# A change to a kernel

A Trainium2 kernel in Tile for eight cores. Each change is traced through the code before it is run; then its result is given, and at the end why.

## The inputs

From the reference program:

~~~python
kernel_name = 'mk_decoder_preln_d1_seqx_r4_fae1e5'
~~~

The reference program's inputs, by name, type and shape, before any split over the cores:

~~~text
x: bfloat16 [2, 1024, 256]
ctx_768: bfloat16 [2, 154, 192]
L0_attn_Wq: bfloat16 [256, 256]
L0_attn_bq: bfloat16 [256]
L0_attn_Wk: bfloat16 [256, 256]
L0_attn_bk: bfloat16 [256]
L0_attn_Wv: bfloat16 [256, 256]
L0_attn_bv: bfloat16 [256]
L0_attn_Wo: bfloat16 [256, 256]
L0_attn_bo: bfloat16 [256]
L0_xattn_w_q: bfloat16 [256, 1024]
L0_xattn_w_k: bfloat16 [192, 1024]
L0_xattn_w_v: bfloat16 [192, 1024]
L0_xattn_w_o: bfloat16 [1024, 256]
L0_xattn_b_o: bfloat16 [256]
L0_ffn_w_router: bfloat16 [16, 256]
L0_ffn_gate_up_proj: bfloat16 [16, 256, 1024]
L0_ffn_down_proj: bfloat16 [16, 512, 256]
L0_ffn_w_gate: bfloat16 [512, 256]
L0_ffn_w_up: bfloat16 [512, 256]
L0_ffn_w_down: bfloat16 [256, 512]
~~~

## The kernel

This version passes the check below.

~~~python
import concourse.bass as bass
import concourse.tile as tile
from concourse import mybir
from concourse.libnrt import PhysicalAddress, logical_to_physical_core_id
from concourse.kernels.custom_comms.operand import get_peer_info
ACT = mybir.ActivationFunctionType
ALU = mybir.AluOpType
AX = mybir.AxisListType
F32, F16, BF = mybir.dt.float32, mybir.dt.float16, mybir.dt.bfloat16
C = 64
def input_shard_spec():
    return {"x": ("core_a", None, None), "ctx_768": ("core_a", None, None)}
def kernel(tc, ins, outs):
    nc = tc.nc
    from contextlib import ExitStack
    with ExitStack() as es:
        body(nc, tc, ins, outs[0], es)
def body(nc, tc, ins, out, es):
    V, S, G, T, SP = nc.vector, nc.scalar, nc.gpsimd, nc.tensor, nc.sync
    cst = es.enter_context(tc.sbuf_pool(name="cst", bufs=1))
    wk = es.enter_context(tc.sbuf_pool(name="wk", bufs=2))
    ps = es.enter_context(tc.psum_pool(name="ps", bufs=2))
    front_cm = tc.sbuf_pool(name="front", bufs=1)
    front = front_cm.__enter__()
    NE_ = 8
    n_ = [0]
    def sb(shape, dt, name):
        return cst.tile(shape, dt, name=name)
    def fr(shape, dt, name):
        return front.tile(shape, dt, name=name)
    def tmp(shape, dt, tag, bufs=2):
        n_[0] += 1
        return wk.tile(shape, dt, name=f"{tag}_{n_[0]}", tag=tag, bufs=bufs)
    def ftmp(shape, dt, tag, bufs=2):
        n_[0] += 1
        return front.tile(shape, dt, name=f"{tag}_{n_[0]}", tag=tag, bufs=bufs)
    def psS(shape=(128, 1024), dt=F32):
        n_[0] += 1
        return ps.tile(list(shape), dt, name=f"S{n_[0]}", tag="S", bufs=2)
    def psM(shape=(128, 512), dt=F32):
        n_[0] += 1
        return ps.tile(list(shape), dt, name=f"M{n_[0]}", tag="M", bufs=2)
    def psA(shape=(128, 512), dt=F32):
        n_[0] += 1
        return ps.tile(list(shape), dt, name=f"A{n_[0]}", tag="A", bufs=2)
    x = ins["x"][0]
    x_all = fr([128, 8, 256], BF, "x_all")
    xq = fr([128, 2, 256], BF, "xq")
    xqv = x.rearrange("(t p j) d -> j p t d", p=128, j=4)
    def load_x(i, n):
        SP.dma_start(out=x_all[:, i:i + n, :], in_=x[128 * i:128 * (i + n)].rearrange("(t p) d -> p t d", p=128))
    def loadw(name, rows, cols, nm, al=None):
        k = rows // 128
        w = (al or sb)([128, k, cols], BF, nm)
        SP.dma_start(out=w[:], in_=ins[name].rearrange("(k p) n -> p k n", p=128))
        return w
    jv = S.partition_id() % 4
    load_x(0, 1)
    S.dma_start(out=xq[:, 0, :], in_=xqv[bass.ds(jv, 1), :, 0, :].rearrange("a p d -> (a p) d"))
    load_x(1, 2)
    Wq_ = loadw("L0_attn_Wq", 256, 256, "Wq_", fr)
    S.dma_start(out=xq[:, 1, :], in_=xqv[bass.ds(jv, 1), :, 1, :].rearrange("a p d -> (a p) d"))
    bq = fr([128, 2], BF, "bq")
    SP.dma_start(out=bq[:], in_=ins["L0_attn_bq"].rearrange("(t p) -> p t", p=128), allow_slow_non_contiguous=True)
    Wk_ = loadw("L0_attn_Wk", 256, 256, "Wk_", fr)
    Wv_ = loadw("L0_attn_Wv", 256, 256, "Wv_", fr)
    load_x(3, 1)
    bv = fr([128, 2], BF, "bv")
    SP.dma_start(out=bv[:], in_=ins["L0_attn_bv"].rearrange("(t p) -> p t", p=128), allow_slow_non_contiguous=True)
    ctx = ins["ctx_768"][0]
    cx0 = fr([128, 192], BF, "cx0")
    cx1 = fr([128, 192], BF, "cx1")
    SP.dma_start(out=cx0[:], in_=ctx[0:128, :])
    SP.dma_start(out=cx1[0:26, :], in_=ctx[128:154, :])
    wk2 = fr([128, 2, 1024], BF, "wk2")
    wv2 = fr([128, 2, 1024], BF, "wv2")
    def load_w2(w, nm):
        SP.dma_start(out=w[:, 0, :], in_=ins[nm][0:128, :])
        SP.dma_start(out=w[0:64, 1, :], in_=ins[nm][128:192, :])
    load_x(4, 2)
    load_x(6, 2)
    load_w2(wk2, "L0_xattn_w_k")
    load_w2(wv2, "L0_xattn_w_v")
    def ones_select(shape, dt, name, sels):
        t = sb(shape, dt, name)
        G.memset(t[:], 1.0)
        for pat, base, cm, op in sels:
            G.affine_select(out=t[:], in_=t[:], pattern=pat, compare_op=op, fill=0.0, base=base, channel_multiplier=cm)
        return t
    idh = ones_select([128, 128], F16, "idh", [([[1, 128]], 0, -1, ALU.is_equal)])
    mhalf = sb([128, 2], F32, "mhalf")
    G.memset(mhalf[:], -0.5)
    epst = sb([128, 1], F32, "epst")
    V.memset(epst[:], 1e-5)
    S.preload_act_table_set("natural_log_exp_and_others")
    wz = fr([128, 512], BF, "wz")
    V.memset(wz[:], 0.0)
    zs = psS([128, 512])
    for _ in range(12):
        T.matmul(zs[:], lhsT=wz[:, 0:128], rhs=wz[:], start=True, stop=True)
    idb = ones_select([128, 128], BF, "idb", [([[1, 128]], 0, -1, ALU.is_equal)])
    hm = ones_select([128, 8, 32], F16, "hm", [([[-16, 8], [0, 32]], 0, 1, ALU.is_ge),
                                               ([[16, 8], [0, 32]], 15, -1, ALU.is_ge)])
    wide = sb([128, 33, 4], BF, "wide")
    G.memset(wide[:], 1.0)
    G.affine_select(out=wide[:], in_=wide[:], pattern=[[4, 33], [1, 4]], compare_op=ALU.is_ge, fill=0.0,
                    base=0, channel_multiplier=-1)
    for w in (wk2, wv2):
        G.memset(w[64:128, 1, :], 0.0)
    lastS, lastA, mark = [], [], {}
    def ln_stats(xt, mv, dep=None):
        st = tmp([128, 6], F32, "st")
        i = V.bn_stats(out=st[:], in_=xt)
        if dep is not None:
            after(i, dep)
        V.bn_aggr(out=mv, in_=st[:])
        return i
    def rstd_of(var, n, tag, act=False, dep=None):
        r = tmp([128, n], F32, tag + "r", 4)
        if act:
            l = tmp([128, n], F32, tag + "l", 4)
            i = S.activation(l[:], var, ACT.Ln, bias=epst[:])
            if dep is not None:
                after(i, dep)
            mark["rs"] = S.activation(r[:], l[:], ACT.Exp, scale=-0.5)
            return r
        v = tmp([128, n], F32, tag + "v", 4)
        V.tensor_scalar(out=v[:], in0=var, scalar1=1e-5, scalar2=None, op0=ALU.add)
        G.tensor_tensor(out=r[:], in0=v[:], in1=mhalf[:, 0:n], op=ALU.pow)
        return r
    KZ = sb([128, 8, 2, 128], F16, "KZ")
    KRf = sb([128, 1280], F16, "KRf")
    KR = KRf[:, 0:1024].rearrange("p (g a n) -> p g a n", g=4, a=2)
    V2 = sb([128, 16, 65], F16, "V2")
    VR = sb([128, 4, 4, 65], F16, "VR")
    def prep_ctx():
        cT = fr([128, 2, 154], BF, "cT")
        G.memset(cT[64:128, 1, :], 0.0)
        pt = psM([128, 2, 256], BF)
        T.transpose(pt[:, 0, 0:128], cx0[:, 0:128], idb[:])
        T.transpose(pt[0:64, 1, 0:128], cx0[:, 128:192], idb[:])
        T.transpose(pt[:, 0, 128:154], cx1[0:26, 0:128], idb[0:26, 0:26])
        T.transpose(pt[0:64, 1, 128:154], cx1[0:26, 128:192], idb[0:26, 0:26])
        V.tensor_copy(cT[:, 0, :], pt[:, 0, 0:154])
        V.tensor_copy(cT[0:64, 1, :], pt[0:64, 1, 0:154])
        cT4 = fr([128, 2, 4, 32], BF, "cT4")
        G.memset(cT4[:], 0.0)
        for i in range(4):
            G.tensor_copy(cT4[:, :, i, 0:26], cT[:, :, 128:154])
        yield
        G.memset(KZ[:], 0.0)
        G.memset(KRf[:], 0.0)
        for g in range(4):
            pk = psM([128, 2, 256])
            for mm in range(2):
                m = 2 * g + mm
                for k in range(2):
                    T.matmul(pk[:, mm, 0:154], lhsT=wk2[:, k, 128 * m:128 * m + 128], rhs=cT[:, k, :], start=k == 0, stop=k == 1)
            ks = ftmp([128, 2, 154], F16, "ks")
            S.copy(ks[:], pk[:, :, 0:154])
            for e in range(2):
                rows = slice(64 * e, 64 * e + 64)
                G.tensor_copy(KZ[rows, 2 * g:2 * g + 2, e, :], ks[rows, :, 0:128])
                b = 256 * g + 32 * e
                G.tensor_copy(KRf[rows, b:b + 384].rearrange("p (a n) -> p a n", a=2)[:, :, 0:26], ks[rows, :, 128:154])
            yield
        G.memset(VR[:], 0.0)
        G.memset(V2[:, :, 64:65], 1.0)
        for i in range(4):
            G.memset(VR[32 * i:32 * i + 26, :, i, 64:65], 1.0)
        for c in range(2):
            cs = slice(512 * c, 512 * c + 512)
            pv1 = psM([128, 512])
            for k in range(2):
                T.matmul(pv1[:], lhsT=cT[:, k, 0:128], rhs=wv2[:, k, cs], start=k == 0, stop=k == 1)
            S.copy(V2[:, 8 * c:8 * c + 8, 0:64], pv1[:].rearrange("p (h d) -> p h d", d=64))
            yield
            pv2 = psM([128, 512])
            for k in range(2):
                T.matmul(pv2[:], lhsT=cT4[:, k].rearrange("p a b -> p (a b)"), rhs=wv2[:, k, cs], start=k == 0, stop=k == 1)
            for i in range(4):
                rows = slice(32 * i, 32 * i + 32)
                (S.copy if c else V.tensor_copy)(VR[rows, 2 * c:2 * c + 2, i, 0:64],
                              pv2[rows, :].rearrange("p (g i d) -> p g i d", g=2, i=4)[:, :, i, :])
            yield
    xnT = fr([128, 2, 1024], F16, "xnT")
    xqT = fr([128, 2, 256], F16, "xqT")
    KT = fr([128, 2, 1024], F16, "KT")
    QB = fr([128, 2, 8, 256], F16, "QB")
    Va = fr([128, 8, 16, 17], F16, "Va")
    bqf = sb([128, 2], F32, "bqf")
    def after(inst, dep):
        tc.add_manual_dep(inst.ins, dep.ins.name, mybir.DependencyInfo(
            mybir.DependencyClass.NoSync, mybir.DependencyReason.DATA), reason="order")
    def xt_of(i):
        return x_all[:, i, :] if i < 8 else xq[:, i - 8, :]
    def front_stats(grp, dep=None, adep=None):
        m = tmp([128, 2, 2], F32, "mv", 5)
        for a, i in enumerate(grp):
            ln_stats(xt_of(i), m[:, a, :], dep)
        return m, rstd_of(m[:, :, 1], 2, "ln1", True, adep)
    def front_xT(i, a, mr, psf, cp):
        m, r = mr
        xn = ftmp([128, 256], F16, "xn", 4)
        V.tensor_scalar(out=xn[:], in0=xt_of(i), scalar1=m[:, a, 0:1], scalar2=r[:, a:a + 1],
                        op0=ALU.subtract, op1=ALU.mult)
        pt = psf([128, 2, 128], F16)
        for k in range(2):
            T.transpose(pt[:, k, :], xn[:, 128 * k:128 * k + 128], idh[:])
        return cp(xnT[:, :, 128 * i:128 * i + 128] if i < 8 else xqT[:, :, 128 * (i - 8):128 * (i - 7)], pt[:])
    def kproj(i, n, psf, cp=V.tensor_copy):
        pk = psf([128, 2, 128 * n])
        for t in range(2):
            for k in range(2):
                T.matmul(pk[:, t, :], lhsT=Wk_[:, k, 128 * t:128 * t + 128], rhs=xnT[:, k, 128 * i:128 * (i + n)],
                         start=k == 0, stop=k == 1)
        cp(KT[:, :, 128 * i:128 * (i + n)], pk[:])
    def qproj(qt, psf):
        pq = psf([128, 2, 128])
        qT = ftmp([128, 2, 128], F16, "qT")
        for t in range(2):
            for k in range(2):
                T.matmul(pq[:, t, :], lhsT=Wq_[:, k, 128 * t:128 * t + 128], rhs=xqT[:, k, 128 * qt:128 * qt + 128],
                         start=k == 0, stop=k == 1)
            ai = S.activation(qT[:, t, :], pq[:, t, :], ACT.Identity, bias=bqf[:, t:t + 1])
        for t in range(2):
            vi = V.tensor_tensor(out=QB[:, t, :, 128 * qt:128 * qt + 128].rearrange("p i (a b) -> p i a b", b=32),
                            in0=qT[:, t, :].rearrange("p (a b) -> p a b", b=32).unsqueeze(1).to_broadcast([128, 8, 4, 32]),
                            in1=hm[:].unsqueeze(2).to_broadcast([128, 8, 4, 32]), op=ALU.mult)
        return ai, vi
    def vproj(i, psf):
        pv_ = psf([128, 256])
        for k in range(2):
            T.matmul(pv_[:], lhsT=xnT[:, k, 128 * i:128 * i + 128], rhs=Wv_[:, k, :], start=k == 0, stop=k == 1)
        (S.copy if i >= 4 else V.tensor_copy)(Va[:, i, :, 0:16], pv_[:].rearrange("p (h d) -> p h d", h=16))
    m0 = front_stats((0, 8))
    m1 = front_stats((1, 2))
    V.tensor_copy(bqf[:], bq[:])
    front_xT(8, 1, m0, psM, S.copy)
    front_xT(0, 0, m0, psA, S.copy)
    qa, qv = qproj(0, psM)
    kproj(0, 1, psA, S.copy)
    front_xT(1, 0, m1, psA, V.tensor_copy)
    front_xT(2, 1, m1, psA, V.tensor_copy)
    m2 = front_stats((3, 9), qv, qa)
    cmask = sb([128, 32], BF, "cmask")
    after(S.copy(cmask[:], wide[:, 0:32, bass.ds(jv, 1)].rearrange("p a b -> p (a b)")), qa)
    G.memset(Va[:, :, :, 16:17], 1.0)
    def front_rest():
        kproj(1, 1, psM, S.copy)
        vproj(0, psM)
        yield
        kproj(2, 1, psM)
        front_xT(9, 1, m2, psM, V.tensor_copy)
        front_xT(3, 0, m2, psM, V.tensor_copy)
        yield
        vproj(1, psM)
        yield
        kproj(3, 1, psM)
        qproj(1, psM)
        yield
        vproj(2, psM)
        m3 = front_stats((4, 5), qv, qa)
        yield
        vproj(3, psM)
        m4 = front_stats((6, 7), qv, qa)
        yield
        front_xT(4, 0, m3, psM, V.tensor_copy)
        front_xT(5, 1, m3, psM, V.tensor_copy)
        yield
        kproj(4, 2, psM)
        front_xT(6, 0, m4, psM, V.tensor_copy)
        front_xT(7, 1, m4, psM, V.tensor_copy)
        yield
        kproj(6, 2, psM)
        yield
        for i in range(4, 8):
            vproj(i, psM)
            yield
    brow = sb([128, 2, 256], BF, "brow")
    G.memset(brow[:], 0.0)
    SP.dma_start(out=brow[0:1, 0, :], in_=ins["L0_attn_bo"].rearrange("(a n) -> a n", a=1))
    SP.dma_start(out=brow[0:1, 1, :], in_=ins["L0_xattn_b_o"].rearrange("(a n) -> a n", a=1))
    Wo_ = loadw("L0_attn_Wo", 256, 256, "Wo_")
    wq2 = loadw("L0_xattn_w_q", 256, 1024, "wq2")
    wo2 = loadw("L0_xattn_w_o", 1024, 256, "wo2")
    wrn = fr([16, 256], BF, "wrn")
    SP.dma_start(out=wrn[:], in_=ins["L0_ffn_w_router"][:, :])
    wgn = loadw("L0_ffn_w_gate", 512, 256, "wgn")
    wun = loadw("L0_ffn_w_up", 512, 256, "wun")
    wdn = loadw("L0_ffn_w_down", 256, 512, "wdn")
    egu, edn = {}, {}
    def load_expert(e, al):
        egu[e] = al([128, 2, 1024], BF, f"egu{e}")
        edn[e] = al([128, 4, 256], BF, f"edn{e}")
        SP.dma_start(out=egu[e][:], in_=ins["L0_ffn_gate_up_proj"][e].rearrange("(k p) n -> p k n", p=128))
        SP.dma_start(out=edn[e][:], in_=ins["L0_ffn_down_proj"][e].rearrange("(k p) n -> p k n", p=128))
    gath = sb([128, 2, 2, 4, 256], BF, "gath")
    for e in range(NE_):
        load_expert(e, sb)
    Pz = {}
    for o in (32, 64, 96):
        for r in range(2):
            Pz[o, r] = fr([128, 8, 128], BF, f"Pz{o}_{r}")
            G.memset(Pz[o, r][:, :, 0:o], 0.0)
    E0 = sb([128, 128], BF, "E0")
    G.memset(E0[:], 0.0)
    G.memset(E0[0:1, :], 1.0)
    def late_consts():
        crow = sb([128, 16], BF, "crow")
        G.iota(crow[:], [[C, 16]], base=0, channel_multiplier=0, allow_small_or_imprecise_dtypes=True)
        U = ones_select([128, 128], BF, "U", [([[1, 128]], -1, -1, ALU.is_ge)])
        on128 = sb([128, 128], BF, "on128")
        G.memset(on128[:], 1.0)
        iota_s = sb([128, 1024], F16, "iota_s")
        G.iota(iota_s[:], [[1, 1024]], base=0, channel_multiplier=0, allow_small_or_imprecise_dtypes=True)
        pidx = sb([128, 8], F32, "pidx")
        G.iota(pidx[:], [[128, 8]], base=0, channel_multiplier=1, allow_small_or_imprecise_dtypes=True)
        return U, on128, iota_s, pidx, crow
    def prep_res():
        bvb = fr([128, 2, 128], BF, "bvb")
        ib = V.tensor_copy(bvb[:], bv[:].unsqueeze(2).to_broadcast([128, 2, 128]))
        after(ib, qv)
        pb = psM([128, 256])
        for t in range(2):
            T.matmul(pb[:], lhsT=bvb[:, t, :], rhs=Wo_[:, t, :], start=t == 0, stop=False)
        T.matmul(pb[:], lhsT=E0[:], rhs=brow[:, 0, :], start=False, stop=True)
        xr = sb([128, 2, 256], F32, "xr")
        for t in range(2):
            V.tensor_add(xr[:, t, :], xq[:, t, :], pb[:])
        return xr
    def prep_ffn():
        def tr(dst, srcs, behind, cbehind):
            pt = psA([128, len(srcs), 128], BF)
            for a, s in enumerate(srcs):
                after(T.transpose(pt[:, a, :], s, idb[:]), behind)
            c = S.copy(dst, pt[:])
            if cbehind is not None:
                after(c, cbehind)
            return c
        late_ = []
        for wT, wn in ((wgT, wgn), (wuT, wun)):
            for k in range(2):
                late_.append(tr(wT[:, k, :].rearrange("p (a b) -> p a b", a=4), [wn[:, a, 128 * k:128 * k + 128] for a in range(4)],
                   lastS[-1], None))
        yield late_
        for k in range(2):
            tr(wdT[:, :, 128 * k:128 * k + 128], [wdn[:, k, 128 * a:128 * a + 128] for a in range(4)], mark["Trx"], mark["ex", 1])
        yield
    def prep_router():
        wrT = sb([128, 2, 16], BF, "wrT")
        pt = psA([128, 2, 16], BF)
        for k in range(2):
            T.transpose(pt[:, k, :], wrn[:, 128 * k:128 * k + 128], idb[0:16, 0:16])
        S.copy(wrT[:], pt[:])
        return wrT
    pvps = [psA([128, 16, 17]) for _ in range(2)]
    x1 = sb([128, 2, 256], F32, "x1")
    rls = sb([128, 4, 16, 1], F32, "rls")
    nz = {32: 0, 64: 0, 96: 0}
    def scores(qt, kb, t):
        d = kb - 4 * qt
        o = max(0, 32 * d)
        s_ = psS([128, 8, 128])
        for a in range(0, 8, 4):
            mi = T.matmul(s_[:, a:a + 4, o:], lhsT=KT[:, t, 128 * kb:128 * kb + 128],
                     rhs=QB[:, t, a:a + 4, 128 * qt + o:128 * qt + 128], start=True, stop=True)
        lastS.append(mi)
        if o:
            P = Pz[o, nz[o] % 2]
            nz[o] += 1
        else:
            P = ftmp([128, 8, 128], BF, "P0", 3)
        S.activation(P[:, :, o:], s_[:, :, o:], ACT.Exp, scale=0.25)
        if d >= 0:
            V.tensor_tensor(out=P[:, :, o:o + 32], in0=P[:, :, o:o + 32],
                            in1=cmask[:].unsqueeze(1).to_broadcast([128, 8, 32]), op=ALU.mult)
        return P
    def pv(qt, kb, t, P):
        for h in range(8):
            T.matmul(pvps[qt][:, 8 * t + h, :], lhsT=P[:, h, :], rhs=Va[:, kb, 8 * t + h, :],
                     start=kb == 0 and t == 0 and h == 0, stop=kb == 4 * qt + 3 and t == 1 and h == 7, skip_group_check=True)
    def attention(units):
        prev = None
        for u in units:
            P = scores(*u)
            yield
            if prev:
                pv(*prev)
            prev = (*u, P)
        pv(*prev)
    def attn_out(qt):
        rl = rls[:, qt]
        V.reciprocal(rl, pvps[qt][:, :, 16:17])
        y = tmp([128, 16, 16], F16, "y")
        V.tensor_mul(y[:], pvps[qt][:, :, 0:16], rl.to_broadcast([128, 16, 16]))
        yf = y[:].rearrange("p h d -> p (h d)")
        yield
        pt = psM([128, 2, 128], F16)
        for k in range(2):
            T.transpose(pt[:, k, :], yf[:, 128 * k:128 * k + 128], idh[:])
        yT = tmp([128, 2, 128], F16, "yT")
        V.tensor_copy(yT[:], pt[:])
        yield
        po = psM([128, 256])
        for k in range(2):
            T.matmul(po[:], lhsT=yT[:, k, :], rhs=Wo_[:, k, :], start=k == 0, stop=k == 1)
        V.tensor_add(x1[:, qt, :], xr[:, qt, :], po[:])
        yield
    x2 = sb([128, 2, 256], F32, "x2")
    wgT = sb([128, 2, 512], BF, "wgT")
    wuT = sb([128, 2, 512], BF, "wuT")
    wdT = sb([128, 4, 256], BF, "wdT")
    def norm_T(src, tag, act=False):
        m_ = tmp([128, 2], F32, "mvq")
        mark["bn"] = ln_stats(src, m_[:])
        r = rstd_of(m_[:, 1:2], 1, "lnq", act)
        xn = tmp([128, 256], F16, tag)
        mark["xn"] = V.tensor_scalar(out=xn[:], in0=src, scalar1=m_[:, 0:1], scalar2=r[:], op0=ALU.subtract, op1=ALU.mult)
        yield
        pt = psM([128, 2, 128], F16)
        for k in range(2):
            i = T.transpose(pt[:, k, :], xn[:, 128 * k:128 * k + 128], idh[:])
            mark["T2" if k else "Tr"] = i
        return xn, pt
    def cross(qt, alt):
        _, pt = yield from norm_T(x1[:, qt, :], "xn1", True)
        mark["rsx"], mark["xnx"], mark["Trx"] = mark["rs"], mark["xn"], mark["T2"]
        xT = tmp([128, 2, 128], F16, "xT")
        V.tensor_copy(xT[:], pt[:])
        yield
        q2 = tmp([128, 8, 128], F16, "q2")
        P2 = tmp([128, 16, 128], BF, "P2")
        PR = tmp([128, 4, 128], BF, "PR")
        for a in range(4):
            pq = psM([128, 2, 128])
            for m in range(2):
                for k in range(2):
                    mark["q2", qt] = T.matmul(pq[:, m, :], lhsT=wq2[:, k, 128 * (2 * a + m):128 * (2 * a + m) + 128], rhs=xT[:, k, :],
                             start=k == 0, stop=k == 1)
            (V.tensor_copy if a % 2 else alt)(q2[:, 2 * a:2 * a + 2, :], pq[:])
            if a % 2:
                yield
        for half in range(2):
            for q in range(2 * half, 2 * half + 2):
                s_ = psS([128, 4, 128])
                for a in range(4):
                    h = 4 * q + a
                    mark["S", qt] = T.matmul(s_[:, a, :], lhsT=KZ[:, h // 2, h % 2, :], rhs=q2[:, h // 2, :], start=True, stop=True)
                ai = mark['ex', qt] = S.activation(P2[:, 4 * q:4 * q + 4, :], s_[:], ACT.Exp, scale=0.125)
            if half == 1:
                sr = psM([128, 4, 128])
                for g in range(4):
                    for mm in range(2):
                        T.matmul(sr[:, g, :], lhsT=KR[:, g, mm, :], rhs=q2[:, 2 * g + mm, :], start=mm == 0, stop=mm == 1)
                S.activation(PR[:], sr[:], ACT.Exp, scale=0.125)
            yield
        if qt:
            lastA.append(ai)
        y = tmp([128, 16, 64], F16, "y2", 2)
        yf = y[:].rearrange("p h d -> p (h d)")
        yT = tmp([128, 8, 128], F16, "y2T", 2)
        rl = rls[:, 2 + qt]
        for half in range(2):
            for b in range(2):
                g = 2 * half + b
                o_ = psS([128, 260])
                ov = o_[:].rearrange("p (i d) -> p i d", d=65)
                for i in range(4):
                    T.matmul(ov[:, i, :], lhsT=P2[:, 4 * g + i, :], rhs=V2[:, 4 * g + i, :], start=i == 0, stop=False,
                             skip_group_check=True)
                mark["pv", qt, g] = T.matmul(o_[:], lhsT=PR[:, g, :], rhs=VR[:, g].rearrange("p i d -> p (i d)"),
                         start=False, stop=True, skip_group_check=True)
                hs = slice(4 * g, 4 * g + 4)
                V.reciprocal(rl[:, hs, :], ov[:, :, 64:65])
                mark["y", qt, g] = V.tensor_mul(y[:, hs, :], ov[:, :, 0:64], rl[:, hs, :].to_broadcast([128, 4, 64]))
            yield
            for b in range(2):
                pt = psA([128, 2, 128], F16)
                for m in range(2):
                    mm = 4 * half + 2 * b + m
                    mark["T", qt] = T.transpose(pt[:, m, :], yf[:, 128 * mm:128 * mm + 128], idh[:])
                mark["yT", qt] = (V.tensor_copy if qt and half and b else alt)(yT[:, mm - 1:mm + 1, :], pt[:])
            yield
        po = psM([128, 256])
        for m in range(8):
            i = T.matmul(po[:], lhsT=yT[:, m, :], rhs=wo2[:, m, :], start=m == 0, stop=False)
            mark["po", qt, m] = i
        mark["po", qt] = T.matmul(po[:], lhsT=E0[:], rhs=brow[:, 1, :], start=False, stop=True)
        V.tensor_add(x2[:, qt, :], x1[:, qt, :], po[:])
        yield
    xn2 = [None, None]
    x2T = sb([128, 2, 2, 128], F16, "x2T")
    oh = sb([128, 2, 16], BF, "oh")
    idx = sb([128, 2], F32, "idx")
    sc = sb([128, 2], F32, "sc")
    def route(qt):
        xn, pt = yield from norm_T(x2[:, qt, :], f"xn2{qt}", True)
        xn2[qt] = xn
        mark["x2T", qt] = (V.tensor_copy if qt else S.copy)(x2T[:, :, qt, :], pt[:])
        lg = psM([128, 16])
        for k in range(2):
            i = T.matmul(lg[:], lhsT=x2T[:, k, qt, :], rhs=wrT[:, k, :], start=k == 0, stop=k == 1)
            mark["lg"] = i
        m8 = tmp([128, 8], F32, "m8")
        V.max(out=m8[:], in_=lg[:])
        i8 = tmp([128, 8], mybir.dt.uint32, "i8")
        V.max_index(out=i8[:], in_max=m8[:], in_values=lg[:])
        mark["idx"] = V.tensor_copy(idx[:, qt:qt + 1], i8[:, 0:1])
        mark["oh"] = V.tensor_scalar(out=oh[:, qt, :], in0=iota_s[:, 0:16], scalar1=idx[:, qt:qt + 1], scalar2=None, op0=ALU.is_equal)
        th = tmp([128, 1], F32, "th")
        mark["th0" if not qt else "th"] = S.activation(th[:], m8[:, 0:1], ACT.Exp, scale=-1.0)
        th1 = tmp([128, 1], F32, "th1")
        mark["th1"] = V.tensor_scalar(out=th1[:], in0=th[:], scalar1=1.0, scalar2=None, op0=ALU.add)
        mark["rc"] = V.reciprocal(sc[:, qt:qt + 1], th1[:])
        yield
    def warm(n, behind):
        z = psM([128, 128])
        for _ in range(n):
            after(T.matmul(z[:], lhsT=idb[:], rhs=idb[:], start=True, stop=True), behind)
    def ltm(shape, dt, tag, bufs=2):
        n_[0] += 1
        return late.tile(shape, dt, name=f"{tag}_{n_[0]}", tag=tag, bufs=bufs)
    slot = sb([128, 2], F32, "slot")
    pos = sb([128, 2], F32, "pos")
    D, px, dl = [], [], []
    def dispatch(qt):
        pp = psM([128, 16])
        T.matmul(pp[:], lhsT=E0[:], rhs=crow[:], start=True, stop=False)
        if qt:
            T.matmul(pp[:], lhsT=on128[:], rhs=oh[:, 0, :], start=False, stop=False)
        mark["pp", qt] = T.matmul(pp[:], lhsT=U[:], rhs=oh[:, qt, :], start=False, stop=True)
        if qt:
            warm(8, mark["pp", 1])
        jk = tmp([128, 16], F32, "jk")
        V.scalar_tensor_tensor(out=jk[:], in0=pp[:], scalar=1.0, in1=oh[:, qt, :], op0=ALU.mult, op1=ALU.mult,
                               accum_out=slot[:, qt:qt + 1])
        d = ltm([128, 1024], F16, "D")
        for c in range(2):
            mark["D", qt, c] = V.tensor_scalar(out=d[:, 512 * c:512 * c + 512], in0=iota_s[:, 512 * c:512 * c + 512], scalar1=slot[:, qt:qt + 1],
                            scalar2=sc[:, qt:qt + 1], op0=ALU.is_equal, op1=ALU.mult)
        D.append(d)
        yield
        for c in range(2):
            if qt == 0:
                px.append(psS([128, 2, 512]))
            for k in range(2):
                mark["px", qt, c, k] = lastX = T.matmul(px[c][:, k, :], lhsT=xn2[qt][:, 128 * k:128 * k + 128], rhs=d[:, 512 * c:512 * c + 512],
                         start=qt == 0, stop=qt == 1)
            if qt:
                for k in range(2):
                    i = (V.tensor_copy if c else S.copy)(Xd[:, k, 512 * c:512 * c + 512], px[c][:, k, :])
                if c == 0:
                    lastA.append(i)
        dl.append(lastX)
        yield
    def slots_T():
        sbc = psM([128, 256])
        for qt in range(2):
            sl = tmp([128, 128], F16, "sl")
            mark["sl", qt] = V.tensor_scalar(out=sl[:], in0=on128[:], scalar1=slot[:, qt:qt + 1], scalar2=None, op0=ALU.mult)
            mi = T.matmul(sbc[:, 128 * qt:128 * qt + 128], lhsT=sl[:], rhs=idh[:], start=True, stop=True)
            after(mi, dl[1])
        sbs = tmp([128, 256], F16, "sbs")
        V.tensor_copy(sbs[:], sbc[:])
        return sbs
    oacc, hTs = [None, None], [None, None]
    def shared(qt, alloc, behind=None, psf=psM):
        hT = alloc([128, 4, 128], BF, "hT")
        for fp in range(2):
            pgu = psf([128, 2, 2, 128])
            for f2 in range(2):
                f = 2 * fp + f2
                for a, w in enumerate((wgT, wuT)):
                    for k in range(2):
                        mi = T.matmul(pgu[:, f2, a, :], lhsT=w[:, k, 128 * f:128 * f + 128], rhs=x2T[:, k, qt, :],
                                      start=k == 0, stop=k == 1)
                        if behind is not None:
                            after(mi, behind)
            sg = alloc([128, 2, 128], BF, "sg")
            ai = S.activation(sg[:], pgu[:, :, 0, :], ACT.Silu)
            if behind is not None:
                after(ai, lastA[-1])
            mark["hT", qt, fp] = V.tensor_mul(hT[:, 2 * fp:2 * fp + 2, :], sg[:], pgu[:, :, 1, :])
            yield
        hTs[qt] = hT
    def shared_down(qt, last, behind=None):
        oacc[qt] = psA([128, 256])
        for f in range(4):
            mi = T.matmul(oacc[qt][:], lhsT=hTs[qt][:, f, :], rhs=wdT[:, f, :], start=f == 0, stop=last and f == 3,
                          skip_group_check=True)
            if behind is not None:
                after(mi, behind)
    def guard():
        o = tmp([128, 64], BF, "ok1")
        rf = rls[:].rearrange("p a h o -> p (a h o)")
        G.tensor_scalar(out=o[:], in0=rf, scalar1=1e25, scalar2=None, op0=ALU.is_le)
        o2 = tmp([128, 64], BF, "ok2")
        G.tensor_scalar(out=o2[:], in0=rf, scalar1=1e-25, scalar2=None, op0=ALU.is_ge)
        okm = tmp([128, 66], BF, "okm")
        G.tensor_tensor(out=okm[:, 0:64], in0=o[:], in1=o2[:], op=ALU.mult)
        first = tmp([128, 2], F32, "first")
        G.tensor_scalar(out=first[:], in0=idx[:], scalar1=float(C), scalar2=None, op0=ALU.mult)
        G.tensor_tensor(out=pos[:], in0=slot[:], in1=first[:], op=ALU.subtract)
        G.tensor_scalar(out=okm[:, 64:66], in0=pos[:], scalar1=C - 0.5, scalar2=None, op0=ALU.is_lt)
        pg = psM([128, 66])
        T.matmul(pg[0:1, :], lhsT=on128[:, 0:1], rhs=okm[:], start=True, stop=True)
        tot = tmp([1, 1], F32, "tot")
        V.tensor_reduce(out=tot[:], in_=pg[0:1, :], axis=AX.X, op=ALU.add)
        flag = tmp([1, 1], mybir.dt.int32, "flag")
        V.tensor_scalar(out=flag[:], in0=tot[:], scalar1=66 * 128 - 0.5, scalar2=None, op0=ALU.is_lt)
        return flag
    def experts(sbs, first):
        last = [first]
        gus, hss, yss, dts = {}, {}, {}, {}
        def pe(i, head):
            if head:
                after(i, last[0])
            last[0] = i
        def gate_up(pr):
            gu = psS([128, 2, 8, C])
            hs = ltm([128, 2, 4, C], BF, "hs", 4)
            for a in range(2):
                e = 2 * pr + a
                for m in range(8):
                    for k in range(2):
                        pe(T.matmul(gu[:, a, m, :], lhsT=egu[e][:, k, 128 * m:128 * m + 128], rhs=Xd[:, k, C * e:C * e + C],
                                    start=k == 0, stop=k == 1), (a, m, k) == (0, 0, 0))
            sg = ltm([128, 2, 4, C], BF, "sge")
            S.activation(sg[:], gu[:, :, 0:4, :], ACT.Silu)
            V.tensor_mul(hs[:], sg[:], gu[:, :, 4:8, :])
            DT = ltm([128, 256], F16, "DT", 4)
            V.tensor_scalar(out=DT[:], in0=sbs[:], scalar1=pidx[:, pr:pr + 1], scalar2=None, op0=ALU.is_equal)
            hss[pr], dts[pr] = hs, DT
        def down(pr):
            hs = hss[pr]
            py = psM([128, 256])
            for f in range(4):
                for a in range(2):
                    pe(T.matmul(py[64 * a:64 * a + 64, :], lhsT=hs[:, a, f, :], rhs=edn[2 * pr + a][:, f, :],
                                start=f == 0, stop=f == 3), (f, a) == (0, 0))
            ys = ltm([128, 256], BF, "ys", 4)
            S.copy(ys[:], py[:])
            yss[pr] = ys
        def combine(pr, qts=(0, 1)):
            for qt in qts:
                pe(T.matmul(oacc[qt][:], lhsT=dts[pr][:, 128 * qt:128 * qt + 128], rhs=yss[pr][:], start=False, stop=pr == 7,
                            skip_group_check=True), qt == qts[0])
        for k in range(5):
            if k < 4:
                gate_up(2 * k)
            if k:
                down(2 * k - 2)
                if k == 4:
                    combine(4)
                    combine(5)
                down(2 * k - 1)
            if k < 4:
                gate_up(2 * k + 1)
            if k and k < 3:
                combine(2 * k - 2)
                combine(2 * k - 1)
            if k == 1:
                flag = guard()
        combine(6)
        combine(7)
        return flag
    def slow(ob):
        with tc.sbuf_pool(name="slow", bufs=1) as sp:
            def st(shape, dt, tag, bufs=1):
                n_[0] += 1
                return sp.tile(shape, dt, name=f"{tag}_{n_[0]}", tag=tag, bufs=bufs)
            def drain(g):
                try:
                    while True:
                        next(g)
                except StopIteration as e:
                    return e.value
            def trs(dst, srcs, idn=None):
                pt = psM([128, len(srcs), 128], srcs[0].dtype)
                for a, s in enumerate(srcs):
                    T.transpose(pt[:, a, :], s, idh[:] if srcs[0].dtype == F16 else idb[:])
                V.tensor_copy(dst, pt[:])
            xa = st([128, 8, 256], BF, "xa")
            SP.dma_start(out=xa[:], in_=x.rearrange("(t p) d -> p t d", p=128))
            w = {}
            for nm in ("Wq", "Wk", "Wv"):
                w[nm] = st([128, 2, 256], BF, nm)
                SP.dma_start(out=w[nm][:], in_=ins["L0_attn_" + nm].rearrange("(k p) n -> p k n", p=128))
            xT = st([128, 2, 1024], F16, "xT")
            for i in range(8):
                m_ = st([128, 2], F32, "m_", 2)
                ln_stats(xa[:, i, :], m_[:])
                r = rstd_of(m_[:, 1:2], 1, "lns")
                xn = st([128, 256], F16, "xn", 2)
                V.tensor_scalar(out=xn[:], in0=xa[:, i, :], scalar1=m_[:, 0:1], scalar2=r[:], op0=ALU.subtract, op1=ALU.mult)
                trs(xT[:, :, 128 * i:128 * i + 128], [xn[:, 0:128], xn[:, 128:256]])
            qx = st([128, 2, 256], F16, "qx")
            for k in range(2):
                S.copy(qx[:, k, :], xT[:, k, :].rearrange("p (i j) -> p i j", j=4)[:, :, bass.ds(jv, 1)].rearrange("p a b -> p (a b)"))
            kT = st([128, 2, 1024], F16, "kT")
            vs = st([128, 8, 256], F16, "vs")
            qT = st([128, 2, 256], F16, "qT")
            for t in range(2):
                for c in range(2):
                    pk = psM([128, 512])
                    for k in range(2):
                        T.matmul(pk[:], lhsT=w["Wk"][:, k, 128 * t:128 * t + 128], rhs=xT[:, k, 512 * c:512 * c + 512],
                                 start=k == 0, stop=k == 1)
                    V.tensor_copy(kT[:, t, 512 * c:512 * c + 512], pk[:])
                pq = psM([128, 256])
                for k in range(2):
                    T.matmul(pq[:], lhsT=w["Wq"][:, k, 128 * t:128 * t + 128], rhs=qx[:, k, :], start=k == 0, stop=k == 1)
                S.activation(qT[:, t, :], pq[:], ACT.Identity, bias=bqf[:, t:t + 1])
            for i in range(8):
                pv_ = psM([128, 256])
                for k in range(2):
                    T.matmul(pv_[:], lhsT=xT[:, k, 128 * i:128 * i + 128], rhs=w["Wv"][:, k, :], start=k == 0, stop=k == 1)
                V.tensor_copy(vs[:, i, :], pv_[:])
            qj = st([128, 4], F32, "qj")
            G.iota(qj[:], [[1, 4]], base=0, channel_multiplier=4, allow_small_or_imprecise_dtypes=True)
            qp = st([128, 2], F32, "qp")
            S.copy(qp[:, 0:1], qj[:, bass.ds(jv, 1)])
            V.tensor_scalar(out=qp[:, 1:2], in0=qp[:, 0:1], scalar1=512.0, scalar2=None, op0=ALU.add)
            def softmax(parts, scale):
                n = len(parts)
                mx = st([128, n], F32, "mx", 2)
                for a, (s, _) in enumerate(parts):
                    V.tensor_reduce(out=mx[:, a:a + 1], in_=s, axis=AX.X, op=ALU.max)
                m1 = st([128, 1], F32, "m1", 2)
                V.tensor_reduce(out=m1[:], in_=mx[:], axis=AX.X, op=ALU.max)
                nm = st([128, 1], F32, "nm", 2)
                V.tensor_scalar(out=nm[:], in0=m1[:], scalar1=-scale, scalar2=None, op0=ALU.mult)
                l = st([128, n], F32, "l", 2)
                for a, (s, d) in enumerate(parts):
                    S.activation(d, s, ACT.Exp, scale=scale, bias=nm[:], accum_out=l[:, a:a + 1])
                l1 = st([128, 1], F32, "l1", 2)
                V.tensor_reduce(out=l1[:], in_=l[:], axis=AX.X, op=ALU.add)
                rl = st([128, 1], F32, "rl", 2)
                V.reciprocal(rl[:], l1[:])
                return rl
            for qt in range(2):
                nk = 512 * (qt + 1)
                ms = st([128, 1024], F32, "ms")
                V.tensor_scalar(out=ms[:], in0=iota_s[:], scalar1=qp[:, qt:qt + 1], scalar2=-1e30, op0=ALU.is_gt, op1=ALU.mult)
                y = st([128, 256], F16, "y")
                for h in range(16):
                    t, i = h // 8, h % 8
                    qz = st([128, 128], F16, "qz", 2)
                    V.tensor_mul(qz[:], qT[:, t, 128 * qt:128 * qt + 128], hm[:, i, 0:1].to_broadcast([128, 128]))
                    s_ = psS([128, 1024])
                    for c in range(qt + 1):
                        T.matmul(s_[:, 512 * c:512 * c + 512], lhsT=qz[:], rhs=kT[:, t, 512 * c:512 * c + 512], start=True, stop=True)
                    sm = st([128, 1024], F32, "sm")
                    V.tensor_add(sm[:, 0:nk], s_[:, 0:nk], ms[:, 0:nk])
                    P = st([128, 1024], F16, "P")
                    rl = softmax([(sm[:, 0:nk], P[:, 0:nk])], 0.25)
                    PT = st([128, 8, 128], F16, "PT")
                    trs(PT[:, 0:nk // 128, :], [P[:, 128 * b:128 * b + 128] for b in range(nk // 128)])
                    o_ = psM([128, 16])
                    for b in range(nk // 128):
                        T.matmul(o_[:], lhsT=PT[:, b, :], rhs=vs[:, b, 16 * h:16 * h + 16], start=b == 0, stop=b == nk // 128 - 1)
                    V.tensor_scalar(out=y[:, 16 * h:16 * h + 16], in0=o_[:], scalar1=rl[:], scalar2=None, op0=ALU.mult)
                yT = st([128, 2, 128], F16, "yT")
                trs(yT[:], [y[:, 0:128], y[:, 128:256]])
                po = psM([128, 256])
                for k in range(2):
                    T.matmul(po[:], lhsT=yT[:, k, :], rhs=Wo_[:, k, :], start=k == 0, stop=k == 1)
                V.tensor_add(x1[:, qt, :], xr[:, qt, :], po[:])
            for qt in range(2):
                xn = drain(norm_T(x1[:, qt, :], "xn1"))[0]
                xc = st([128, 2, 128], F16, "xc")
                trs(xc[:], [xn[:, 0:128], xn[:, 128:256]])
                y = st([128, 16, 64], F16, "yc")
                for m in range(8):
                    pq = psM([128, 128])
                    for k in range(2):
                        T.matmul(pq[:], lhsT=wq2[:, k, 128 * m:128 * m + 128], rhs=xc[:, k, :], start=k == 0, stop=k == 1)
                    q2 = st([128, 128], F16, "q2", 2)
                    V.tensor_copy(q2[:], pq[:])
                    for e in range(2):
                        h = 2 * m + e
                        g, i = h // 4, h % 4
                        s_ = psS([128, 256])
                        T.matmul(s_[:, 0:128], lhsT=q2[:], rhs=KZ[:, m, e, :], start=True, stop=True)
                        T.matmul(s_[:, 128:154], lhsT=q2[:], rhs=KR[:, g, m % 2, 32 * i:32 * i + 26], start=True, stop=True)
                        P = st([128, 256], F16, "Pc", 2)
                        V.memset(P[:], 0.0)
                        rl = softmax([(s_[:, 0:128], P[:, 0:128]), (s_[:, 128:154], P[:, 128 + 32 * i:154 + 32 * i])], 0.125)
                        PT = st([128, 2, 128], F16, "PTc")
                        trs(PT[:], [P[:, 0:128], P[:, 128:256]])
                        o_ = psM([128, 64])
                        T.matmul(o_[:], lhsT=PT[:, 0, :], rhs=V2[:, h, 0:64], start=True, stop=False)
                        T.matmul(o_[:], lhsT=PT[:, 1, :], rhs=VR[:, g, i, 0:64], start=False, stop=True)
                        V.tensor_scalar(out=y[:, h, :], in0=o_[:], scalar1=rl[:], scalar2=None, op0=ALU.mult)
                yf = y[:].rearrange("p h d -> p (h d)")
                yT = st([128, 8, 128], F16, "yTc")
                trs(yT[:], [yf[:, 128 * m:128 * m + 128] for m in range(8)])
                po = psM([128, 256])
                for m in range(8):
                    T.matmul(po[:], lhsT=yT[:, m, :], rhs=wo2[:, m, :], start=m == 0, stop=False)
                T.matmul(po[:], lhsT=E0[:], rhs=brow[:, 1, :], start=False, stop=True)
                V.tensor_add(x2[:, qt, :], x1[:, qt, :], po[:])
            for qt in range(2):
                drain(route(qt))
            ohf = st([128, 2, 16], F32, "ohf")
            V.tensor_copy(ohf[:], oh[:])
            xsT = st([128, 2, 256], F16, "xsT")
            for qt in range(2):
                xs = st([128, 256], F16, "xs")
                V.tensor_scalar(out=xs[:], in0=xn2[qt][:], scalar1=sc[:, qt:qt + 1], scalar2=None, op0=ALU.mult)
                trs(xsT[:, :, 128 * qt:128 * qt + 128], [xs[:, 0:128], xs[:, 128:256]])
            for qt in range(2):
                drain(shared(qt, st))
                shared_down(qt, True)
            acc = st([128, 2, 256], F32, "acc")
            for qt in range(2):
                V.tensor_add(acc[:, qt, :], x2[:, qt, :], oacc[qt][:])
            for e in range(16):
                wgu = st([128, 2, 1024], BF, "wgu", 2)
                wdn_ = st([128, 4, 256], BF, "wdn_", 2)
                SP.dma_start(out=wgu[:], in_=ins["L0_ffn_gate_up_proj"][e].rearrange("(k p) n -> p k n", p=128))
                SP.dma_start(out=wdn_[:], in_=ins["L0_ffn_down_proj"][e].rearrange("(k p) n -> p k n", p=128))
                hT = st([128, 4, 256], BF, "hTe", 2)
                for f in range(4):
                    pgu = psM([128, 2, 256])
                    for a in range(2):
                        for k in range(2):
                            T.matmul(pgu[:, a, :], lhsT=wgu[:, k, 512 * a + 128 * f:512 * a + 128 * f + 128], rhs=xsT[:, k, :],
                                     start=k == 0, stop=k == 1)
                    sg = st([128, 256], BF, "sge", 2)
                    S.activation(sg[:], pgu[:, 0, :], ACT.Silu)
                    V.tensor_mul(hT[:, f, :], sg[:], pgu[:, 1, :])
                for qt in range(2):
                    py = psA([128, 256])
                    for f in range(4):
                        T.matmul(py[:], lhsT=hT[:, f, 128 * qt:128 * qt + 128], rhs=wdn_[:, f, :], start=f == 0, stop=f == 3)
                    V.scalar_tensor_tensor(out=acc[:, qt, :], in0=py[:], scalar=ohf[:, qt, e:e + 1], in1=acc[:, qt, :],
                                           op0=ALU.mult, op1=ALU.add)
            for qt in range(2):
                G.tensor_copy(ob[qt][:], acc[:, qt, :])
    def chain(*gens):
        for g in gens:
            yield from g
    def run(main, fill=()):
        fill = iter(fill)
        for _ in main:
            next(fill, None)
        for _ in fill:
            pass
    def steps(g, n):
        while True:
            for i in range(n):
                if next(g, g) is g:
                    return
            yield
    rest = front_rest()
    run(attention([(0, kb, t) for kb in range(4) for t in range(2)]), steps(rest, 2))
    xr = prep_res()
    U, on128, iota_s, pidx, crow = late_consts()
    wrT = prep_router()
    c0 = chain(attn_out(0), cross(0, V.tensor_copy))
    att = attention([(1, kb, t) for kb in range(8) for t in range(2)])
    pc = prep_ctx()
    for n, _ in enumerate(att):
        next(pc, None)
        if n < 7:
            next(c0, None)
    front_cm.__exit__(None, None, None)
    late_cm = tc.sbuf_pool(name="late", bufs=1, reuse_waits="tile")
    late = late_cm.__enter__()
    def lt(shape, dt, name):
        return late.tile(shape, dt, name=name)
    for e in range(NE_, 16):
        load_expert(e, lt)
    Xd = lt([128, 2, 1024], F16, "Xd")
    c1 = chain(attn_out(1), cross(1, S.copy))
    d0 = dispatch(0)
    c0 = chain(c0, route(0), d0)
    pf = prep_ffn()
    gu_copies = next(pf)
    for g in "1010101010110110":
        next(c0 if g == "0" else c1, None)
    next(pf)
    for i in gu_copies[2:]:
        after(i, mark["rsx"])
    after(mark["y", 0, 1], mark["xnx"])
    for g in "11111000":
        next(c0 if g == "0" else c1, None)
    for g in (c1, c0):
        for _ in g:
            pass
    silu = S.preload_act_table_set("silu_and_others")
    lastA.append(silu)
    for m in range(9):
        after(mark["po", 0, m] if m < 8 else mark["po", 0], mark["pv", 1, m // 3])
    for i, j in (("bn", ("y", 1, 2)), ("Tr", ("T", 1)), ("lg", ("po", 1)), ("th0", ("yT", 1))):
        after(mark[i], mark[j])
    run(shared(0, ltm, mark["po", 1], psA))
    run(route(1))
    run(dispatch(1))
    after(silu, mark["th"])
    after(mark["th1"], mark["idx"])
    after(mark["rc"], mark["oh"])
    after(mark["D", 0, 0], mark["xn"])
    after(mark["D", 0, 1], mark["x2T", 1])
    for k in range(2):
        after(mark["px", 0, 0, k], mark["lg"])
        after(mark["px", 0, 1, k], mark["lg"])
        after(mark["hT", 0, k], mark["D", 1, 1])
    shared_down(0, False, dl[1])
    run(shared(1, ltm, dl[1]))
    shared_down(1, False, dl[1])
    sbs = slots_T()
    after(mark["sl", 0], mark["D", 1, 1])
    flag = experts(sbs, dl[1])
    ob = [sb([128, 256], BF, f"ob{qt}") for qt in range(2)]
    for qt in range(2):
        V.tensor_add(ob[qt][:], x2[:, qt, :], oacc[qt][:])
    late_cm.__exit__(None, None, None)
    bad = nc.values_load(flag[:], min_val=0, max_val=1)
    with tc.If(bad > 0, preferred_fallthrough_block=False):
        slow(ob)
    gather(nc, tc, ob, out, gath)
def gather(nc, tc, ob, out, gath):
    SP = nc.sync
    ov = out.rearrange("b (t p j) d -> b t p j d", p=128, j=4)
    NE = 8
    with tc.collective(replica_groups=[list(range(8))], shared_outs=[gath[:]], sems=4) as cc:
        for arm in tc.SwitchCoreId([mybir.EngineType.Pool], n=128):
            r = arm.logical % 8
            dst = PhysicalAddress.from_phys(
                logical_to_physical_core_id(arm.logical - r, arm.node_id_4), node_id=arm.node_id_4)
            peer = get_peer_info(arm.pa, dst)
            mask, n = 0, 0
            for i in range(16):
                if peer.peer_dma_mask >> i & 1 and n < NE:
                    mask |= 1 << i
                    n += 1
            assert n == NE, n
            if not r:
                cc.wait_entry_barrier(synchronizes=[gath[:]])
            for t in range(2 if r else 0):
                cc.remote_dma(gath[:, t, r // 4, r % 4, :], ob[t][:], remote_sem=cc.sems[2 * t + r // 4], pid=dst.pnc, routing_id=dst.rid,
                              dma_engine_mask=mask)
            if r == 0:
                for t in range(2):
                    for b in range(2):
                        cc.wait_inc(cc.sems[2 * t + b], (4 if b else 3) * NE, acquire=[gath[:, t, b]])
    pid = SP.partition_id()
    with tc.If(pid == 0):
        for t in range(2):
            SP.dma_start(out=ov[0, t, :, 0], in_=ob[t][:])
        for t in range(2):
            SP.dma_start(out=ov[0, t, :, 1:4], in_=gath[:, t, 0, 1:4])
            SP.dma_start(out=ov[1, t], in_=gath[:, t, 1])
~~~

## The check

Each version is built for the chip and then run in the instruction-level simulator with its race detector on. The run must end, and the outputs must be finite and agree with the reference within bounds. A version can fail by a data race, a semaphore race, a deadlock, NaN or inf, wrong values, a read of memory that it has not written, or a refusal by the build. The simulator fills memory that was never written with NaN and refuses most reads of bytes that still belong to an earlier tile. Tile gives a tile its slot at its first write; tiles of one tag take their slots in the order in which the code first writes them, while other ready work may be reordered; a deadlock over slots is found when the kernel is built. The race detector takes semaphore waits and drains, with what follows from them, as order. Queue order serves between TensorE's matmuls and transposes, except in the row-tile case below; on another engine it does not order a compute instruction's write after an earlier compute instruction's read, whatever the distance. It also counts as data races, when nothing orders them, two engines on one PSUM bank and 32-partition quadrant, reads included; two matmuls from different row tiles of one tiling mode into one bank and quadrant; and two Pool instructions in which different Q7 cores both read or both write the same 16 partitions, the cores being counted from each operand's start partition. A wait on an engine's compute instruction covers its earlier compute instructions. Most reads of SBUF or PSUM bytes last written under another tensor's name are refused, padding included.

## Change 1, to the kernel above

~~~diff
--- before.py
+++ after.py
@@ -113,7 +113,7 @@
         i = V.bn_stats(out=st[:], in_=xt)
         if dep is not None:
             after(i, dep)
-        V.bn_aggr(out=mv, in_=st[:])
+        mark["ag"] = V.bn_aggr(out=mv, in_=st[:])
         return i
     def rstd_of(var, n, tag, act=False, dep=None):
         r = tmp([128, n], F32, tag + "r", 4)
@@ -329,6 +329,7 @@
         for t in range(2):
             V.tensor_add(xr[:, t, :], xq[:, t, :], pb[:])
         return xr
+    wcopies = []
     def prep_ffn():
         def tr(dst, srcs, behind, cbehind):
             pt = psA([128, len(srcs), 128], BF)
@@ -337,13 +338,16 @@
             c = S.copy(dst, pt[:])
             if cbehind is not None:
                 after(c, cbehind)
-            return c
-        late_ = []
-        for wT, wn in ((wgT, wgn), (wuT, wun)):
-            for k in range(2):
-                late_.append(tr(wT[:, k, :].rearrange("p (a b) -> p a b", a=4), [wn[:, a, 128 * k:128 * k + 128] for a in range(4)],
-                   lastS[-1], None))
-        yield late_
+            wcopies.append(c)
+        def gu(wT, wn, k, behind, cbehind=None):
+            tr(wT[:, k, :].rearrange("p (a b) -> p a b", a=4), [wn[:, a, 128 * k:128 * k + 128] for a in range(4)], behind, cbehind)
+        gu(wgT, wgn, 0, lastS[-1])
+        yield
+        gu(wgT, wgn, 1, mark["aoT"])
+        yield
+        gu(wuT, wun, 0, mark["aoP"])
+        gu(wuT, wun, 1, mark["aoP"])
+        yield
         for k in range(2):
             tr(wdT[:, :, 128 * k:128 * k + 128], [wdn[:, k, 128 * a:128 * a + 128] for a in range(4)], mark["Trx"], mark["ex", 1])
         yield
@@ -398,13 +402,13 @@
         yield
         pt = psM([128, 2, 128], F16)
         for k in range(2):
-            T.transpose(pt[:, k, :], yf[:, 128 * k:128 * k + 128], idh[:])
+            mark["aoT"] = T.transpose(pt[:, k, :], yf[:, 128 * k:128 * k + 128], idh[:])
         yT = tmp([128, 2, 128], F16, "yT")
         V.tensor_copy(yT[:], pt[:])
         yield
         po = psM([128, 256])
         for k in range(2):
-            T.matmul(po[:], lhsT=yT[:, k, :], rhs=Wo_[:, k, :], start=k == 0, stop=k == 1)
+            mark["aoP"] = T.matmul(po[:], lhsT=yT[:, k, :], rhs=Wo_[:, k, :], start=k == 0, stop=k == 1)
         V.tensor_add(x1[:, qt, :], xr[:, qt, :], po[:])
         yield
     x2 = sb([128, 2, 256], F32, "x2")
@@ -427,7 +431,8 @@
         _, pt = yield from norm_T(x1[:, qt, :], "xn1", True)
         mark["rsx"], mark["xnx"], mark["Trx"] = mark["rs"], mark["xn"], mark["T2"]
         xT = tmp([128, 2, 128], F16, "xT")
-        V.tensor_copy(xT[:], pt[:])
+        mark["agx"] = mark["ag"]
+        mark["xTx"] = V.tensor_copy(xT[:], pt[:])
         yield
         q2 = tmp([128, 8, 128], F16, "q2")
         P2 = tmp([128, 16, 128], BF, "P2")
@@ -452,7 +457,7 @@
                 sr = psM([128, 4, 128])
                 for g in range(4):
                     for mm in range(2):
-                        T.matmul(sr[:, g, :], lhsT=KR[:, g, mm, :], rhs=q2[:, 2 * g + mm, :], start=mm == 0, stop=mm == 1)
+                        mark.setdefault(("SR", qt), []).append(T.matmul(sr[:, g, :], lhsT=KR[:, g, mm, :], rhs=q2[:, 2 * g + mm, :], start=mm == 0, stop=mm == 1))
                 S.activation(PR[:], sr[:], ACT.Exp, scale=0.125)
             yield
         if qt:
@@ -479,8 +484,9 @@
                 pt = psA([128, 2, 128], F16)
                 for m in range(2):
                     mm = 4 * half + 2 * b + m
-                    mark["T", qt] = T.transpose(pt[:, m, :], yf[:, 128 * mm:128 * mm + 128], idh[:])
-                mark["yT", qt] = (V.tensor_copy if qt and half and b else alt)(yT[:, mm - 1:mm + 1, :], pt[:])
+                    mark["T", qt] = i = T.transpose(pt[:, m, :], yf[:, 128 * mm:128 * mm + 128], idh[:])
+                    mark.setdefault(("T", qt, 2 * half + b), []).append(i)
+                mark["yT", qt] = mark["yT", qt, 2 * half + b] = (V.tensor_copy if qt and half and b else alt)(yT[:, mm - 1:mm + 1, :], pt[:])
             yield
         po = psM([128, 256])
         for m in range(8):
@@ -878,13 +884,17 @@
     d0 = dispatch(0)
     c0 = chain(c0, route(0), d0)
     pf = prep_ffn()
-    gu_copies = next(pf)
-    for g in "1010101010110110":
-        next(c0 if g == "0" else c1, None)
-    next(pf)
-    for i in gu_copies[2:]:
+    for g in "p101p1p001010110110p":
+        next({"0": c0, "1": c1, "p": pf}[g], None)
+    for i in wcopies[2:4]:
         after(i, mark["rsx"])
+    after(mark["y", 0, 0], mark["agx"])
     after(mark["y", 0, 1], mark["xnx"])
+    after(mark["y", 0, 2], mark["xTx"])
+    for b in range(2):
+        after(mark["yT", 0, b], mark["xTx"])
+        for i in mark["T", 0, b]:
+            after(i, mark["Trx"])
     for g in "11111000":
         next(c0 if g == "0" else c1, None)
     for g in (c1, c0):
~~~

### Trace

1. The hunks in order.
   - `ln_stats` records `mark["ag"]` for the aggregate.
   - A list `wcopies` is added, and `tr` appends its copy to it.
   - `prep_ffn` now yields four times: gate k=0 behind `lastS[-1]`, gate k=1 behind `mark["aoT"]`, both up halves behind `mark["aoP"]`, then `wdT`. The tiles are tag A, and the targets are `wgT`, `wuT` and `wdT`.
   - `attn_out` records `aoT` and `aoP`.
   - `cross` records `agx` and `xTx`, a list `("SR", qt)`, lists `("T", qt, g)`, and copies `("yT", qt, g)`.
   - The driver string becomes `"p101p1p001010110110p"`.
   - Order edges are added for `y,0,0`, `y,0,2`, `yT,0,0..1` and `T,0,0..1`.

2. Generator counts. The string holds four p, and `prep_ffn` has four yields, so no StopIteration arises. Without p it is `1011001010110110`: nine 1 and seven 0, the same totals as the old string. `c0` has already taken 7 steps in the attention loop: 3 of `attn_out(0)`, 1 norm, 1 xT, 2 q2. Its seven 0 are steps 8 to 14, ending with the write of `x2[:, 0, :]`. `c1` takes steps 1 to 9, ending after the second score half.

3. Interleaving by hand: p gate0; c1-1 (`y`); c0-8 (scores); c1-2 (transposes, `aoT`); p gate1; c1-3 (`aoP`, `x1`); p up0, up1; c0-9 (with `sr`); c0-10 (pv half 0, `y,0,0`, `y,0,1`); c1-4 (bn, ag, xn); c0-11 (T half 0); c1-5 (`Trx`, `xTx`); c0-12 (`y,0,2`); c1-6; c1-7; c0-13; c1-8; c1-9; c0-14; p wd. At the second p, `aoT` is the one of qt=1. At the third, `aoP` is too. The last p reads `mark["Trx"]` from c1-5 and `mark["ex", 1]` from c1-9. Every key is set before its read.

4. Is a mark overwritten by the wrong instance? `mark["agx"] = mark["ag"]` runs at c1-5. Between c1-4 and c1-5 only c0-11 runs, and it contains no `ln_stats`. `rs`, `xn` and `T2` are likewise those of cross(1). `route(0)` starts only at c0-15, in the later string. The values from cross(0) are replaced at c1-5, before the edges are added. Good.

5. Key types. `("T", 0, 0)` is a list of two transposes, while `("T", 1)` stays a single instruction, as the later `("Tr", ("T", 1))` needs. `mark["T", qt] = i = ...` assigns both names. `("yT", 0, b)` for b of 0 and 1 is set in half 0. `("SR", qt)` is never read. In `cross`, `i` is a loop name that is reassigned before its later use.

6. Engines of the new edges. `after` makes NoSync edges, so the two ends should share an engine. `y,0,0` and `ag` are both Vector; `y,0,2` and `xTx` are both Vector. `yT,0,b` uses `alt`, which for cross(0) is `V.tensor_copy`, so Vector on both ends. `T,0,b` and `Trx` are TensorE. Gate and up transposes against `aoT` and `aoP` are TensorE. `wcopies[2:4]` against `rsx` are ScalarE. `wcopies[2:4]` are the up copies, the same pair as the old `gu_copies[2:]`. No data ordering rests on these edges; Tile still derives it from accesses.

7. Could `y,0,0` behind `ag` close a loop? `ag` needs `st`, `mvq` and `x1[:, 1]`. `x1[:, 1]` needs `po` of c1-3 (tag M), `yT` and `pvps[1]`. None of these reads `y2` or an S tile of cross(0). While delayed, `y,0,0` holds one S slot and, with `y,0,1`, both. The S tiles that `x1[:, 1]` depends on are attention scores, first written before the o_ tiles. Tag `st` and tag `mvq` have two slots each, whose earlier holders are finished statistics. No loop.

8. Tag M, two slots, order around the change: c1-2 pt, c1-3 po, c0-9 sr, c1-5 pt, c1-6 and c1-7 q2, c1-9 sr, c0-14 po. Previously sr of c0-9 preceded po of c1-3. Now sr needs the slot of c1-2 pt, freed by the `yT` copy in `attn_out(1)`. The c1-5 pt needs po (freed by the add into `x1`) or sr (freed by the `PR` activation of cross(0)). Neither waits for `y,0,*` or `T,0,*`. So `Trx` and `xTx` are reachable.

9. Tag A, two slots: gate0, gate1, up0, up1, T half 0 (two), T half 1 (two), wd (two), then cross(1). Does gate0 find a slot? `pvps[0]` is released by `attn_out(0)`. Gate1 waits for `aoT`, which needs `pvps[1]` read through `y`; `aoT` writes tag M, so it needs no A slot. Up0 and up1 hold both slots until `rsx`, which needs only `ag`, and no A tile. T half 0 then waits for `Trx`, which needs only M. Its copies wait for `xTx`, again only M. wd copies wait for `ex,1`: that needs q2 of cross(1) (M) and S slots behind o_ of c0-12, freed by `y,0,2` and `y,0,3`, the former after `xTx`. `ex,1` needs no A tile. Closed.

10. Combination with the older edges: `po,0,m` waits for `pv,1,m//3`. `pv,1,g` depends on scores of cross(1), thus on `xTx`, and never on `T,0,*`. The M tile of c0-14 is written after the c1-9 sr in code order, and cross(1) takes no further M tile until its own po at c1-14. `bn` (route 0) waits for `y,1,2`, downstream of everything above. Each new edge points to a prerequisite in cross(1) that has no ancestor among delayed cross(0) instructions. The graph stays acyclic.

11. Data and memory. `wgn`, `wun` and `wdn` are `sb` tiles, untouched by the exit of `front`. `wgT`, `wuT` and `wdT` are fully written, two k each or two column halves, before `shared(0)` is traced. An A tile of `[128, 4, 128]` BF is 1024 bytes, one bank; the shapes are unchanged. No pool tile is added, so no space sum is due. The Trainium skill's bank × quadrant rule is met because live tiles sit in separate banks, Tile serializes any same-bank pair of two engines within a tile, and Tile orders a slot's reuse.

12. In `slow`, `ln_stats` and `route` only overwrite marks that nothing reads afterwards. No arithmetic changes, so values stay the same.

13. Weighing: no fault was met. The riskiest item is the delay of `T,0,b` behind `Trx` across a full tag A and a two-slot tag M. It is closed by `pt = psM([128, 2, 128], F16)` in `norm_T`, whose slot comes from tiles freed without cross(0)'s half outputs. The forecast is a pass, with a residual doubt over slot deadlock.

Verdict before the run: it passes the check (chance of passing: 87 in 100).

### Result

The version passed the check.

## Why change 1 passed

A near version deadlocked:

~~~text
concourse.bass_interp.DeadlockException: Deadlock detected!
Tile S162_1101 (needed by I-1102, InstMatmult from kernel.py::472) is waiting for a slot of tag 'S' of pool 'ps' (bufs=2); all of that tag's slots are held by S151_1062, S152_1070.
If the tiles on a line above must be live at the same time, raise bufs= for their tag or give some of them another tag.
Core 0, ins I-1003, InstMatmult from kernel.py::336 deadlocked waiting for instruction I-1058, InstMatmult from kernel.py::408 to start in instruction I-1003
Core 0, ins I-1004, InstMatmult from kernel.py::336 deadlocked waiting for instruction I-1058, InstMatmult from kernel.py::408 to start in instruction I-1004
[cut]
~~~

From that version to this one:

~~~diff
--- before.py
+++ after.py
@@ -330,20 +330,23 @@
             V.tensor_add(xr[:, t, :], xq[:, t, :], pb[:])
         return xr
+    wcopies = []
     def prep_ffn():
         def tr(dst, srcs, behind, cbehind):
             pt = psA([128, len(srcs), 128], BF)
             for a, s in enumerate(srcs):
-                ts.append(T.transpose(pt[:, a, :], s, idb[:]))
-                after(ts[-1], behind)
+                after(T.transpose(pt[:, a, :], s, idb[:]), behind)
             c = S.copy(dst, pt[:])
             if cbehind is not None:
                 after(c, cbehind)
-            return c
-        late_, ts = [], []
-        for wT, wn in ((wgT, wgn), (wuT, wun)):
-            for k in range(2):
-                late_.append(tr(wT[:, k, :].rearrange("p (a b) -> p a b", a=4), [wn[:, a, 128 * k:128 * k + 128] for a in range(4)],
-                   lastS[-1], None))
-        yield late_, ts
+            wcopies.append(c)
+        def gu(wT, wn, k, behind, cbehind=None):
+            tr(wT[:, k, :].rearrange("p (a b) -> p a b", a=4), [wn[:, a, 128 * k:128 * k + 128] for a in range(4)], behind, cbehind)
+        gu(wgT, wgn, 0, lastS[-1])
+        yield
+        gu(wgT, wgn, 1, mark["aoT"])
+        yield
+        gu(wuT, wun, 0, mark["aoP"])
+        gu(wuT, wun, 1, mark["aoP"])
+        yield
         for k in range(2):
             tr(wdT[:, :, 128 * k:128 * k + 128], [wdn[:, k, 128 * a:128 * a + 128] for a in range(4)], mark["Trx"], mark["ex", 1])
@@ -882,15 +885,8 @@
     c0 = chain(c0, route(0), d0)
     pf = prep_ffn()
-    gu_copies, gu_ts = next(pf)
-    for g in "1010101010110110":
-        next(c0 if g == "0" else c1, None)
-    next(pf)
-    for i in gu_copies[2:]:
+    for g in "p101p1p001010110110p":
+        next({"0": c0, "1": c1, "p": pf}[g], None)
+    for i in wcopies[2:4]:
         after(i, mark["rsx"])
-    gu_ts = gu_ts[:16]
-    for i, j in zip(gu_ts[4:], [mark["aoT"]] * 4 + [mark["aoP"]] * 8):
-        after(i, j)
-    for i in mark["SR", 0]:
-        after(i, mark["aoP"])
     after(mark["y", 0, 0], mark["agx"])
     after(mark["y", 0, 1], mark["xnx"])
~~~

The tight spot is tag M, which has two slots and is first written in code order. `attn_out(1)` writes its `po` there, and `cross(0)` writes `sr`. The near version traced `"1010101010110110"`, so `sr` came before that `po`. It also added `for i in mark["SR", 0]: after(i, mark["aoP"])`. The matmuls that first write `sr` then waited for a matmul into `po`, while `po` could take its slot only after `sr` had. That is a cycle.

The message fits. By the printed line offsets, kernel.py::408 is the `mark["aoP"]` matmul, and I-1003 and I-1004 are `prep_ffn` transposes waiting for it to start. Counting the tile numbers along the near string makes S151 and S152 the half 0 `o_` tiles of `cross(0)`, and S162 the first half 1 `o_`. The first two are held because `y,0,0` and `y,0,1` wait for `agx` and `xnx`, which need `x1` from that `po`. The S line is thus a likely symptom; the cut message does not name the M pair.

Here `"p101p1p001010110110p"` puts the third `attn_out(1)` step before the `sr` step, and the SR edge is gone. `po` takes its slot first, so the remaining edges on `y`, `yT` and `T` all point at instructions that can run. The slot rule comes from the stated check.

On a chip. No chip run of this version is shown, and a pass in the simulator leaves that open.

The trace in hindsight. The forecast was right. Step 8 decided it: it lists tag M with the `po` of c1-3 ahead of the `sr` of c0-9 and notes the old order was the reverse. It did not say that the reverse order plus an SR edge makes a cycle; step 5 only found the list unread, which is true here.

Step 10 is false in "Each new edge points to a prerequisite in cross(1) that has no ancestor among delayed cross(0) instructions": the edges to `aoT` and `aoP` point into `attn_out(1)` and delay 12 `prep_ffn` transposes, 4 behind `aoT` and 8 behind `aoP`. Step 9 treats the edges to `aoT` correctly.

The string count recounts to nine 1, seven 0 and four p. The result settles the doubt over slot deadlock left in step 13.

To carry over. When an order edge is added between matmuls that first write two tiles of one tag, check that the tile of the waiting matmul comes later in code order than the tile of the one it waits for.
